# A change to a kernel

A Trainium2 kernel in Tile for eight cores. Each change is traced through the code before it is run; then its result is given, and at the end why.

## The inputs

From the reference program:

~~~python
kernel_name = 'mk_recurrent_d1_jaxref_r8_281d79'
~~~

The reference program's inputs, by name, type and shape, before any split over the cores:

~~~text
L0_attn_x: bfloat16 [16, 256, 128]
L0_attn_Wq: bfloat16 [128, 128]
L0_attn_Aq: bfloat16 [128, 8]
L0_attn_Bq: bfloat16 [8, 128]
L0_attn_Wk: bfloat16 [128, 128]
L0_attn_Ak: bfloat16 [128, 8]
L0_attn_Bk: bfloat16 [8, 128]
L0_attn_Wv: bfloat16 [128, 128]
L0_attn_Av: bfloat16 [128, 8]
L0_attn_Bv: bfloat16 [8, 128]
L0_attn_Wp: bfloat16 [128, 128]
L0_ffn_W1: bfloat16 [8, 128, 512]
L0_ffn_b1: bfloat16 [8, 512]
L0_ffn_W2: bfloat16 [8, 512, 128]
L0_ffn_b2: bfloat16 [8, 128]
L0_ffn_Wr: bfloat16 [128, 8]
L0_ffn_br: bfloat16 [8]
~~~

## The kernel

This version passes the check below.

~~~python
import contextlib
import numpy as np
import ml_dtypes
import concourse.bass as bass
import concourse.tile as tile
from concourse import mybir
from concourse.libnrt import PhysicalAddress, get_dma_mask_from_physical, logical_to_physical_core_id
BF = mybir.dt.bfloat16
F16 = mybir.dt.float16
F32 = mybir.dt.float32
ACTF = mybir.ActivationFunctionType
OP = mybir.AluOpType
AX = mybir.AxisListType
NEG = -1.0e30
MROW = 11
MSC = 64.0
CAP = 128
def input_shard_spec():
    return {"L0_attn_x": (("core_a", "core_b", "hbm"), None, None)}
def _bc(ap, axis, n):
    shape = list(ap.shape)
    shape[axis] = n
    return ap.broadcast_to(shape)
def _consts():
    ident = np.eye(128)
    k = np.arange(32)[:, None]
    c = np.arange(32)[None, :]
    u = np.arange(224)[None, :]
    tri1 = np.where((c > k) | (k == 31), NEG, 0.0)
    win1 = np.where(k == 31, u < 96, (u - 96 == k)).astype(np.float64)
    tri2 = np.where((k > c) | (k == 0), NEG, 0.0)
    win2 = np.where(k == 0, u >= 128, (u - 96 == k)).astype(np.float64)
    mc = np.tile(np.concatenate([tri1, tri2, win1, win2], axis=1), (4, 1))
    jt = np.zeros((128, 256))
    for p in range(128):
        if p % 32 in (8, 9, 10):
            jt[p] = np.arange(256)
        if p % 32 == MROW:
            jt[p] = MSC
    start = 2.0 ** (-(2.0 ** (-(4 - 3))))
    slopes = [np.float32(start * start**i) for i in range(16)]
    al = np.zeros((128, 4), np.float32)
    for g in range(4):
        for r in range(4):
            s = np.float32(slopes[4 * g + r])
            for k in range(3):
                part = np.float32(s.astype(ml_dtypes.bfloat16))
                al[32 * r + 8 + k, g] = -part
                s = np.float32(s - part)
    rank = np.tile(8.0 - np.arange(8), (128, 1))
    base = np.tile(float(CAP) * np.arange(8), (128, 1))
    before = np.arange(128)[:, None] < np.arange(128)[None, :]
    p = np.arange(128)[:, None]
    slot = np.concatenate([p + CAP * np.arange(8), CAP * p, CAP * p + CAP, 0 * p + CAP * np.arange(9)], axis=1)
    return (
        np.concatenate([ident, al, rank, base], axis=1).astype(ml_dtypes.bfloat16),
        np.concatenate([jt, mc, before], axis=1).astype(ml_dtypes.bfloat16),
        np.arange(8 * CAP)[None, :].astype(np.float16),
        slot.astype(np.float32),
    )
def kernel(tc, ins, outs):
    nc = tc.nc
    x_d = ins["L0_attn_x"]
    out = outs[0]
    ca_np, cb_np, ci_np, cs_np = _consts()
    ca_d = nc.inline_tensor(ca_np, name="ca")
    cb_d = nc.inline_tensor(cb_np, name="cb")
    ci_d = nc.inline_tensor(ci_np, name="ci")
    cs_d = nc.inline_tensor(cs_np, name="cs")
    with (
        tc.sbuf_pool(name="s", bufs=1) as s,
        tc.sbuf_pool(name="w", bufs=2) as w,
        tc.psum_pool(name="pa", bufs=2) as pa,
        tc.psum_pool(name="pf", bufs=1) as pf,
        tc.psum_pool(name="pg", bufs=1) as pg,
        tc.psum_pool(name="py", bufs=1) as py,
        tc.psum_pool(name="pm", bufs=1) as pm,
    ):
        x = s.tile([128, 2, 2, 128], BF, name="x")
        ca = s.tile([128, 148], BF, name="ca")
        cb = s.tile([128, 896], BF, name="cb")
        ci = s.tile([128, 8 * CAP], F16, name="ci")
        cs = s.tile([128, 19], F32, name="cs")
        la = s.tile([128, 3, 32], BF, name="la")
        lb = s.tile([128, 128], BF, name="lb")
        wqkv = s.tile([128, 3, 128], BF, name="wqkv")
        wp = s.tile([128, 128], BF, name="wp")
        wr = s.tile([128, 8], BF, name="wr")
        br = s.tile([128, 8], BF, name="br")
        b1 = s.tile([8, 512], BF, name="b1")
        bT = s.tile([128, 8, 4], BF, name="bT")
        nbT = s.tile([128, 8, 4], BF, name="nbT")
        cst = s.tile([128, 128], BF, name="cst")
        nots = s.tile([128, 512], F16, name="nots")
        w1 = s.tile([128, 8, 512], BF, name="w1")
        w2 = s.tile([128, 8, 4, 128], BF, name="w2")
        nc.vector.memset(la[:], 0.0)
        with tc.manual_schedule(engines={mybir.EngineType.SP, mybir.EngineType.Activation}):
            nc.sync.dma_start(out=x[:], in_=x_d[:, :, :].rearrange("b (p c) d -> p b c d", c=2))
            tiny = s.tile([128, 4], F32, name="tiny")
            tiny3 = s.tile([128, 4], F32, name="tiny3")
            nc.vector.memset(tiny[:], 1.0)
            nc.scalar.activation(tiny3[:], tiny[:], ACTF.Exp)
            A = [ins["L0_attn_A" + n] for n in "qkv"]
            W = [ins["L0_attn_W" + n] for n in "qkv"]
            nc.sync.dma_start(out=la[:, 0, 0:8], in_=A[0][:, :])
            nc.scalar.dma_start(out=la[:, 2, 0:8], in_=A[2][:, :])
            nc.sync.dma_start(out=la[:, 1, 0:8], in_=A[1][:, :])
            nc.scalar.dma_start(out=ca[:], in_=ca_d[:, :])
            nc.sync.dma_start(out=wqkv[:, 0], in_=W[0][:, :])
            nc.sync.dma_start(out=wqkv[:, 1], in_=W[1][:, :])
            nc.scalar.dma_start(out=wqkv[:, 2], in_=W[2][:, :])
            for i, n in enumerate("qkv"):
                nc.gpsimd.dma_start(out=lb[32 * i : 32 * i + 8, :], in_=ins["L0_attn_B" + n][:, :])
            nc.sync.dma_start(out=wr[:], in_=ins["L0_ffn_Wr"][:, :])
            nc.sync.dma_start(out=cb[:], in_=cb_d[:, :])
            nc.sync.dma_start(out=br[:], in_=_bc(ins["L0_ffn_br"][:].unsqueeze(0), 0, 128))
            nc.sync.dma_start(out=ci[:], in_=_bc(ci_d[:, :], 0, 128))
            nc.sync.dma_start(out=cs[:], in_=cs_d[:, :])
            nc.sync.dma_start(out=wp[:], in_=ins["L0_attn_Wp"][:, :])
            for h in range(2):
                es = slice(4 * h, 4 * h + 4)
                nc.sync.dma_start(out=w1[:, es], in_=ins["L0_ffn_W1"][es].rearrange("e d h -> d e h"))
                nc.sync.dma_start(out=w2[:, es], in_=ins["L0_ffn_W2"][es].rearrange("e (p c) d -> p e c d", c=4))
        ident = ca[:, 0:128]
        alb = ca[:, 128:132]
        rank = ca[:, 132:140]
        base = ca[:, 140:148]
        before = cb[:, 768:896]
        jt = cb[:, 0:256]
        tri = cb[:, 256:320].rearrange("p (m c) -> p m c", m=2)
        win = cb[:, 320:768].rearrange("p (m u) -> p m u", m=2)
        mhalf = s.tile([128, 4], F32, name="mhalf")
        wz = s.tile([128, 512], BF, name="wz")
        ones = s.tile([128, 128], BF, name="ones")
        every = [s.tile([128, 7, 256], BF, name=f"every{b}") for b in range(2)]
        nc.vector.memset(wz[:], 0.0)
        nc.gpsimd.memset(mhalf[:], -0.5)
        tiny2 = s.tile([128, 4], F32, name="tiny2")
        nc.gpsimd.tensor_tensor(tiny2[:], mhalf[:], mhalf[:], OP.mult)
        psel = s.tile([128, 16, 32], BF, name="psel")
        nc.vector.memset(psel[:], 0.0)
        nc.vector.memset(ones[:], 1.0)
        nc.vector.memset(every[0][:], 0.0)
        nc.vector.memset(every[1][:, 3:7], 0.0)
        nc.gpsimd.tensor_copy(psel[:, :, 0:8], ident.rearrange("p (h d) -> p h d", d=8))
        psel = psel[:].rearrange("p h d -> p (h d)")
        nm = [s.tile([128, 128], BF, name=f"nm{i}") for i in range(2)]
        v1 = s.tile([128, 4, 16, 9], F16, name="v1")
        pz = py.tile([128, 512], F32, name="pz", tag="y")
        def pre(n):
            for _ in range(n):
                nc.tensor.matmul(pz[:], wz[:, 0:128], wz[:], start=True, stop=True)
        pre(6)
        al = s.tile([128, 4], F32, name="al")
        st = s.tile([128, 4, 6], F32, name="st")
        mv = s.tile([128, 4, 2], F32, name="mv")
        ve = s.tile([128, 4], F32, name="ve")
        rstd = s.tile([128, 4], F32, name="rstd")
        xn = s.tile([128, 4, 128], F16, name="xn")
        xc = x[:].rearrange("p b c d -> p (b c) d")
        aT = s.tile([96, 128], BF, name="aT")
        xT = s.tile([128, 4, 128], BF, name="xT")
        we = s.tile([128, 3, 128], F16, name="we")
        wqT = s.tile([128, 512], F16, name="wqT")
        wkT = s.tile([128, 512], F16, name="wkT")
        wvT = s.tile([128, 128], F16, name="wvT")
        xnT = s.tile([128, 2, 256], F16, name="xnT")
        xnT2 = xnT[:].rearrange("d b t -> d (b t)")
        wpT = s.tile([128, 128], BF, name="wpT")
        mcs = s.tile([128, 4, 8], F32, name="mcs")
        lgc = s.tile([128, 4, 8], F32, name="lgc")
        lmx = s.tile([128, 4], F32, name="lmx")
        eqm = s.tile([128, 4, 8], F32, name="eqm")
        idx = s.tile([128, 4], BF, name="idx")
        oh = s.tile([128, 4, 8], BF, name="oh")
        pc = s.tile([128, 4, 8], F32, name="pc")
        sid = s.tile([128, 4], F32, name="sid")
        sidh = s.tile([128, 4], F16, name="sidh")
        sidb = s.tile([128, 512], F16, name="sidb")
        flag = s.tile([128, 1], mybir.dt.int32, name="flag")
        qT = [s.tile([128, 2, 256], F16, name=f"qT{g}") for g in range(4)]
        kT = [s.tile([128, 2, 256], F16, name=f"kT{g}") for g in range(4)]
        with tc.manual_schedule(
            engines={mybir.EngineType.PE, mybir.EngineType.DVE, mybir.EngineType.Activation, mybir.EngineType.Pool}
        ):
            for c in range(4):
                nc.vector.bn_stats(st[:, c], xc[:, c])
            for c in range(4):
                nc.vector.bn_aggr(mv[:, c], st[:, c])
            nc.vector.tensor_scalar(ve[:], mv[:, :, 1], 1e-5, None, OP.add)
            nc.gpsimd.tensor_tensor(rstd[:], ve[:], mhalf[:], OP.pow)
            nc.vector.tensor_copy(al[:], alb)
            paT = pf.tile([96, 128], BF, name="paT", tag="f")
            nc.tensor.transpose(paT[:], la[:].rearrange("p n r -> p (n r)"), ident)
            nc.scalar.activation(aT[:], paT[:], ACTF.Copy, scale=2.0)
            pt = pg.tile([128, 4, 128], BF, name="pt", tag="g")
            for c in range(4):
                nc.tensor.transpose(pt[:, c], xc[:, c], ident)
            nc.scalar.copy(xT[:], pt[:])
            pab = pa.tile([128, 2, 512], F32, name="pab", tag="a")
            pav = pm.tile([128, 128], F32, name="pav", tag="m")
            for i in range(3):
                dst = pab[:, i, 0:128] if i < 2 else pav[:]
                nc.tensor.matmul(dst, aT[32 * i : 32 * i + 8, :], lb[32 * i : 32 * i + 8, :], start=True, stop=True)
            pre(1)
            nc.vector.tensor_tensor(we[:, 0:2], pab[:, :, 0:128], wqkv[:, 0:2], OP.add)
            nc.vector.tensor_tensor(we[:, 2], pav[:], wqkv[:, 2], OP.add)
            pwq = pf.tile([128, 512], F32, name="pwq", tag="f")
            nc.tensor.matmul(pwq[:], we[:, 0], psel, start=True, stop=True)
            pwk = pg.tile([128, 512], F32, name="pwk", tag="g")
            nc.tensor.matmul(pwk[:], we[:, 1], psel, start=True, stop=True)
            prl = pa.tile([128, 2, 512], F32, name="prl", tag="a")
            rl = prl[:, 0, 0:40].rearrange("p (n e) -> p n e", e=8)
            for c in range(4):
                nc.tensor.matmul(rl[:, c], xT[:, c], wr[:], start=True, stop=True)
            nc.tensor.matmul(rl[:, 4], ones[:], wr[:], start=True, stop=True)
            for c in range(4):
                nc.vector.tensor_scalar(xn[:, c], xc[:, c], mv[:, c, 0:1], rstd[:, c : c + 1], OP.subtract, OP.mult)
            nc.vector.tensor_tensor(mcs[:], _bc(mv[:, :, 0:1], 2, 8), _bc(rl[:, 4:5], 1, 4), OP.mult)
            nc.vector.tensor_tensor(lgc[:], rl[:, 0:4], mcs[:], OP.subtract)
            ptn0 = py.tile([128, 2, 128], F32, name="ptn0", tag="y")
            ptn1 = pm.tile([128, 2, 128], F32, name="ptn1", tag="m")
            for c in range(2):
                nc.tensor.matmul(ptn0[:, c], xn[:, c], ident, start=True, stop=True)
            nc.tensor.matmul(ptn1[:, 1], xn[:, 3], ident, start=True, stop=True)
            nc.tensor.matmul(ptn1[:, 0], xn[:, 2], ident, start=True, stop=True)
            nc.scalar.activation(wqT[:], pwq[:], ACTF.Copy, scale=1.0 / np.sqrt(8.0))
            nc.scalar.copy(wkT[:], pwk[:])
            nc.scalar.copy(xnT[:, 0].rearrange("d (p c) -> d p c", c=2), ptn0[:].rearrange("d c p -> d p c"))
            nc.vector.tensor_copy(xnT[:, 1].rearrange("d (p c) -> d p c", c=2), ptn1[:].rearrange("d c p -> d p c"))
            nc.vector.tensor_tensor(lgc[:], lgc[:], _bc(rstd[:].unsqueeze(2), 2, 8), OP.mult)
            nc.vector.tensor_tensor(lgc[:], lgc[:], _bc(br[:].unsqueeze(1), 1, 4), OP.add)
            nc.vector.tensor_reduce(lmx[:], lgc[:], axis=AX.X, op=OP.max)
            nc.gpsimd.memset(v1[:], 1.0)
            nc.gpsimd.memset(every[1][:, 0:3], 0.0)
            for i in range(2):
                nc.gpsimd.memset(nm[i][:], 0.0)
            nc.gpsimd.memset(cst[:], 0.0)
            nc.gpsimd.memset(nots[:], 1.0)
            def qk(g, bq, bk):
                pq = bq[0].tile([128, 512], F32, name="pq", tag=bq[1])
                pk = bk[0].tile([128, 512], F32, name="pk", tag=bk[1])
                nc.tensor.matmul(pq[:], wqT[:, g * 128 : g * 128 + 128], xnT2, start=True, stop=True)
                nc.tensor.matmul(pk[:], wkT[:, g * 128 : g * 128 + 128], xnT2, start=True, stop=g == 0)
                if g > 0:
                    nc.tensor.matmul(pk[:], ident, _bc(jt.unsqueeze(1), 1, 2), start=False, stop=True)
                nc.scalar.activation(
                    qT[g][:].rearrange("p b t -> p (b t)"), pq[:], ACTF.Identity, bias=al[:, g : g + 1]
                )
                return pk
            def kadd(g, pk):
                pkv = pk[:].rearrange("p (b t) -> p b t", b=2)
                if g == 0:
                    nc.vector.tensor_tensor(kT[g][:], pkv, _bc(jt.unsqueeze(1), 1, 2), OP.add)
                elif g < 3:
                    nc.scalar.copy(kT[g][:], pkv)
                else:
                    nc.vector.tensor_copy(kT[g][:], pkv)
            rankb = _bc(rank.unsqueeze(1), 1, 4)
            kadd(0, qk(0, (pf, "f"), (pg, "g")))
            nc.vector.tensor_tensor(eqm[:], lgc[:], _bc(lmx[:].unsqueeze(2), 2, 8), OP.is_equal)
            nc.vector.tensor_tensor(eqm[:], eqm[:], rankb, OP.mult)
            nc.vector.tensor_reduce(idx[:], eqm[:], axis=AX.X, op=OP.max)
            nc.vector.tensor_tensor(oh[:], rankb, _bc(idx[:].unsqueeze(2), 2, 8), OP.is_equal)
            pk1 = qk(1, (py, "y"), (pm, "m"))
            pwv = pa.tile([128, 2, 512], F32, name="pwv", tag="a")
            nc.tensor.matmul(pwv[:, 0, 0:128], we[:, 2], ident, start=True, stop=True)
            pwp = pwv[:, 1, 64:128].bitcast(BF)
            nc.tensor.transpose(pwp, wp[:], ident)
            nc.scalar.copy(wvT[:], pwv[:, 0, 0:128])
            nc.scalar.activation(wpT[:], pwp, ACTF.Copy, scale=0.5)
            kadd(1, pk1)
        nc.sync.dma_start(out=bT[:], in_=ins["L0_ffn_b1"][:, :].rearrange("e (p c) -> p e c", c=4))
        nc.sync.dma_start(out=b1[:], in_=ins["L0_ffn_b1"][:, :])
        nc.gpsimd.tensor_scalar(nbT[:], bT[:], -1.0, None, OP.mult)
        nc.sync.dma_start(out=cst[32:40], in_=ins["L0_ffn_b2"][:, :])
        sel = s.tile([128, 4, 8 * CAP], F16, name="sel")
        selT = s.tile([128, 8, 512], F16, name="selT")
        xg = s.tile([128, 8 * CAP], F16, name="xg")
        Y = s.tile([128, 8, 128], BF, name="Y")
        yacc = {}
        b1v = b1[:].rearrange("e (p c) -> e p c", c=4)
        def positions():
            pp = pf.tile([128, 5, 8], F32, name="pp", tag="f")
            nc.tensor.matmul(pp[:, 0:4], before, oh[:], start=True, stop=False, skip_group_check=True)
            for k in range(1, 5):
                nc.tensor.matmul(pp[:, k:5], ones[:], oh[:, 0 : 5 - k], start=False, stop=k == 4, skip_group_check=True)
            return pp
        def slots(pp):
            nc.vector.scalar_tensor_tensor(
                pc[:], pp[:, 0:4], CAP - 2.0, _bc(base.unsqueeze(1), 1, 4), OP.min, OP.add
            )
            nc.vector.tensor_reduce(flag[:], pp[:, 4], axis=AX.X, op=OP.max)
            nc.vector.tensor_tensor(pc[:], pc[:], oh[:], OP.mult)
        def slot_ids():
            nc.vector.tensor_reduce(sid[:], pc[:], axis=AX.X, op=OP.add)
            nc.vector.tensor_copy(sidh[:], sid[:])
        def bcast_slots():
            ps = pf.tile([128, 2, 2, 128], F32, name="psid", tag="f")
            for c in range(4):
                nc.tensor.matmul(
                    ps[:, c // 2, c % 2], _bc(sidh[:, c : c + 1], 1, 128), ident, start=True, stop=True
                )
            nc.scalar.copy(sidb[:].rearrange("d (b p c) -> d b c p", b=2, c=2), ps[:])
        def vproj():
            ps = pg.tile([128, 4, 128], F32, name="pv", tag="g")
            for c in range(4):
                nc.tensor.matmul(ps[:, c], xnT2[:, c * 128 : c * 128 + 128], wvT[:], start=True, stop=True)
            nc.scalar.copy(v1[:, :, :, 0:8], ps[:].rearrange("p c (h d) -> p c h d", d=8))
        def select(c):
            nc.vector.tensor_scalar(sel[:, c], ci[:], sid[:, c : c + 1], None, OP.is_equal)
        def selectT(eng, e):
            eng.tensor_scalar(selT[:, e], sidb[:], cs[:, e : e + 1], None, OP.is_equal)
        def absent():
            lt = w.tile([8, 512], F16, name="lt", bufs=1)
            nc.gpsimd.tensor_scalar(lt[:], sidb[0:8], cs[0:8, 8:9], None, OP.is_lt)
            nc.gpsimd.tensor_scalar(nots[0:8], sidb[0:8], cs[0:8, 9:10], None, OP.is_ge)
            nc.gpsimd.tensor_tensor(nots[0:8], nots[0:8], lt[:], OP.add)
        def gather(h, cs_):
            if 0 in cs_:
                yacc["x"] = (pf, py)[h].tile([128, 512], F32, name="pxg", tag="fy"[h])
            ps = yacc["x"]
            cols = slice(512 * h, 512 * h + 512)
            for c in cs_:
                nc.tensor.matmul(ps[:], xn[:, c], sel[:, c, cols], start=c == 0, stop=c == 3)
            if 3 not in cs_:
                return
            nc.scalar.copy(xg[:, cols], ps[:])
        hs = {}
        def up(e):
            ps = pf.tile([128, 4, 128], F32, name="ph", tag="f")
            w1v = w1[:, e].rearrange("d (p c) -> d p c", c=4)
            for c in range(4):
                nc.tensor.matmul(ps[:, c], w1v[:, :, c], xg[:, CAP * e : CAP * e + CAP], start=True, stop=True)
            h = w.tile([128, 4, 128], BF, name="h", bufs=3)
            nc.scalar.copy(h[:, :, CAP - 1], bT[:, e])
            n = CAP - 1
            nc.vector.tensor_tensor(h[:, :, 0:n], ps[:, :, 0:n], _bc(nbT[:, e].unsqueeze(2), 2, n), OP.max)
            hs[e] = h
        def down(e):
            q, i = divmod(e, 4)
            if i == 0:
                yacc["g"] = pg.tile([128, 4, 128], F32, name="pY", tag="g")
            ps = yacc["g"]
            for c in range(4):
                nc.tensor.matmul(ps[:, i], hs[e][:, c], w2[:, e, c], start=c == 0, stop=c == 3)
            if i == 3:
                nc.scalar.copy(Y[:, 4 * q : 4 * q + 4], ps[:])
                for k in range(2):
                    r0 = 8 * k + 4 * q
                    nc.sync.dma_start(out=cst[r0 : r0 + 4], in_=Y[CAP - 2 + k : CAP - 1 + k, 4 * q : 4 * q + 4])
        def unsort(e):
            if e == 0:
                yacc["y"] = py.tile([128, 512], F32, name="yT", tag="y")
            nc.tensor.matmul(yacc["y"][:], Y[:, e], selT[:, e], start=e == 0, stop=False)
        def consts():
            nc.tensor.matmul(yacc["y"][:], cst[:], nots[:], start=False, stop=True)
        def dense():
            yT = yacc["y"]
            nc.tensor.matmul(yT[:], wz[:, 0:128], wz[:], start=True, stop=False, skip_group_check=True)
            with tc.For_i(0, 8) as e:
                ge = w.tile([128, 512], F16, name="ge", bufs=1)
                xm = w.tile([128, 512], F16, name="xm", bufs=1)
                lo, hi = cs[:, bass.ds(e + 10, 1)], cs[:, bass.ds(e + 11, 1)]
                nc.vector.tensor_scalar(ge[:], sidb[:], lo, None, OP.is_ge)
                nc.vector.scalar_tensor_tensor(ge[:], sidb[:], hi, ge[:], OP.is_lt, OP.mult)
                nc.vector.tensor_tensor(xm[:], ge[:], xnT2, OP.mult)
                w1v = w1[:, bass.ds(e, 1)].rearrange("d o (p c) -> d (o p) c", c=4)
                for c in range(4):
                    ps = pf.tile([128, 512], F32, name="phd", tag="f")
                    nc.tensor.matmul(ps[:], w1v[:, :, c], xm[:], start=True, stop=False)
                    nc.tensor.matmul(ps[:], b1v[:, :, c], _bc(ident[0:8, bass.ds(e, 1)], 1, 512), start=False, stop=True)
                    h = w.tile([128, 512], BF, name="hd", bufs=2)
                    nc.scalar.activation(h[:], ps[:], ACTF.Relu)
                    w2v = w2[:, bass.ds(e, 1), c].rearrange("d o p -> d (o p)")
                    nc.tensor.matmul(yT[:], w2v, h[:], start=False, stop=False, skip_group_check=True)
            nc.vector.memset(cst[0:16], 0.0)
        mx = [s.tile([128, 4, 4, 3], F32, name=f"mx{b}") for b in range(2)]
        def rows(n):
            b, m = divmod(n, 8)
            return b, m // 2, (m % 2) ^ (m // 4)
        def masks(S, k, r, m):
            rg = slice(32 * r, 32 * r + 32)
            for blk in range(4):
                dg = S[:, k].rearrange("p (n c) -> p n c", c=128)[:, 0:4:2, 32 * blk : 32 * blk + 32]
                yield dg, win[rg, m, 96 - 32 * blk : 224 - 32 * blk], _bc(tri[rg, m : m + 1], 1, 2)
        def s1(n):
            b, g, rr = rows(n)
            S = pa.tile([128, 2, 512], F32, name="S", tag="a")
            ops = []
            for k in range(2):
                r = 2 * rr + k
                q = qT[g][32 * r : 32 * r + MROW, b]
                kk = kT[g][32 * r : 32 * r + MROW, b]
                ops.append([
                    (S[:, k, 128:384], q[:, 128:256], kk[:, 0:256]),
                    (S[:, k, 0:128], q[:, 0:128], kk[:, 0:128]),
                    *masks(S, k, r, 0),
                ])
            return S, ops
        def emit(lists):
            for t, step in enumerate(zip(*lists)):
                for dst, lh, rh in step:
                    nc.tensor.matmul(dst, lh, rh, start=t == 0, stop=t == len(lists[0]) - 1, skip_group_check=True)
        def rowmax(n, S):
            b, g, rr = rows(n)
            nc.vector.tensor_reduce(
                mx[b][:, g, 2 * rr : 2 * rr + 2, :],
                S[:, :, 0:384].rearrange("p k (n c) -> p k n c", c=128),
                axis=AX.X,
                op=OP.max,
            )
        def fold(n):
            b, g, rr = rows(n)
            m = mx[b][:, g, 2 * rr : 2 * rr + 2]
            t = nm[n % 2]
            nc.vector.tensor_copy(t[:, 0:2], m[:, :, 0])
            nc.vector.tensor_tensor(t[:, 2:4], m[:, :, 1], m[:, :, 2], OP.max)
        mts = {}
        NDMA = 14
        sel4 = s.tile([128, 4], F16, name="sel4")
        nc.gpsimd.tensor_scalar(sel4[:], ident[:, 0:4], MSC, None, OP.mult)
        def fold_b(n):
            b, g, rr = rows(n)
            if "m" not in yacc:
                yacc["m"] = pm.tile([128, 512], F32, name="mall", tag="m")
            ps = yacc["m"][:, 384:448].bitcast(BF)
            nc.tensor.transpose(ps, nm[n % 2][:], ident)
        def fold_c(n):
            b, g, rr = rows(n)
            ps = yacc["m"][:, 384:448].bitcast(BF)
            mt = w.tile([128, 128], F16, name="mT", bufs=4)
            nc.scalar.activation(mt[:], ps, ACTF.Copy, scale=-1.0 / MSC)
            if n < NDMA:
                p0 = 64 * rr + MROW
                for q in range(2):
                    nc.sync.dma_start(
                        out=qT[g][p0 : p0 + 33 : 32, b, 128 * q : 128 * q + 128], in_=mt[2 * q : 2 * q + 2, :]
                    )
            else:
                mts[n] = mt
        o = s.tile([128, 2, 2, 128], BF, name="o")
        oT = s.tile([128, 2, 256], BF, name="oT")
        pend = {}
        po = {}
        def s2(n):
            b, g, rr = rows(n)
            S = pa.tile([128, 2, 512], F32, name="S", tag="a")
            hi = MROW + 1 if n < NDMA else MROW
            ops = []
            for k in range(2):
                r = 2 * rr + k
                q = qT[g][32 * r : 32 * r + hi, b]
                kk = kT[g][32 * r : 32 * r + hi, b]
                ops.append([
                    (S[:, k, 0:256], kk[:, 0:128], q[:, 0:256]),
                    (S[:, k, 256:384], kk[:, 128:256], q[:, 128:256]),
                    *masks(S, k, r, 1),
                ])
            return S, ops
        def submax(n, S):
            if n >= NDMA:
                for k in range(2):
                    for blk in range(3):
                        c = k if blk == 0 else 2 + k
                        nc.tensor.matmul(
                            S[:, k, 128 * blk : 128 * blk + 128],
                            _bc(sel4[:, c : c + 1], 1, 128),
                            mts[n][:],
                            start=False,
                            stop=False,
                            skip_group_check=True,
                        )
        def probs(n, S):
            P = w.tile([128, 2, 384], F16, name="P", bufs=3)
            nc.scalar.activation(P[:], S[:, :, 0:384], ACTF.Exp)
            pend[n] = P
        def pv(n):
            b, g, rr = rows(n)
            P = pend.pop(n)
            if n % 8 == 0:
                bank = pg.tile([128, 288], F32, name="po1", tag="g") if b else yacc["m"]
                po[b] = bank[:, 0:288].rearrange("p (q h d) -> p q h d", q=2, h=16)
            p = po[b]
            for k in range(2):
                hh = 4 * g + 2 * rr + k
                nc.tensor.matmul(p[:, 0, hh], P[:, k, 0:128], v1[:, 2 * b, hh], start=True, stop=True, skip_group_check=True)
                nc.tensor.matmul(p[:, 1, hh], P[:, k, 128:256], v1[:, 2 * b, hh], start=True, stop=False, skip_group_check=True)
                nc.tensor.matmul(p[:, 1, hh], P[:, k, 256:384], v1[:, 2 * b + 1, hh], start=False, stop=True, skip_group_check=True)
        def norm(b, h0, h1):
            p = po[b][:, :, h0:h1]
            rc = w.tile([128, 2, 16], F32, name="rc")
            r = rc[:, :, 0 : h1 - h0]
            nc.vector.reciprocal(r, p[:, :, :, 8])
            nc.vector.tensor_tensor(
                o[:, b].rearrange("p q (h d) -> p q h d", d=8)[:, :, h0:h1],
                p[:, :, :, 0:8],
                _bc(r.unsqueeze(3), 3, 8),
                OP.mult,
            )
        def norm_b(b):
            pt = pf.tile([128, 2, 128], BF, name="poT", tag="f")
            for qb in range(2):
                nc.tensor.transpose(pt[:, qb], o[:, b, qb], ident)
            nc.vector.tensor_copy(oT[:, b], pt[:].rearrange("d q t -> d (q t)"))
        th = s.tile([128, 512], F32, name="th")
        gT = s.tile([128, 2, 256], BF, name="gT")
        gt = s.tile([128, 2, 2, 128], BF, name="gt")
        def gate():
            yT = yacc["y"]
            nc.scalar.activation(th[:], yT[:], ACTF.Tanh, scale=0.5)
            nc.vector.scalar_tensor_tensor(gT[:].rearrange("d b t -> d (b t)"), th[:], 1.0, yT[:], OP.add, OP.mult)
        def gate_b():
            pt = py.tile([128, 2, 2, 128], BF, name="pgt", tag="y")
            for b in range(2):
                gv = gT[:, b].rearrange("d (p c) -> d p c", c=2)
                for c in range(2):
                    nc.tensor.transpose(pt[:, b, c], gv[:, :, c], ident)
            nc.vector.tensor_copy(gt[:], pt[:])
        res = s.tile([128, 2, 2, 128], BF, name="res")
        def final(b):
            ps = pf.tile([128, 2, 128], F32, name="pao", tag="f")
            ov = oT[:, b].rearrange("d (p c) -> d p c", c=2)
            for c in range(2):
                nc.tensor.matmul(ps[:, c], ov[:, :, c], wpT[:], start=True, stop=True)
            t = w.tile([128, 2, 128], BF, name="t")
            nc.vector.tensor_tensor(t[:], ps[:], gt[:, b], OP.mult)
            nc.vector.tensor_tensor(res[:, b], t[:], x[:, b], OP.add)
        def send(cc, b):
            for arm in tc.SwitchCoreId([mybir.EngineType.Pool], n=256):
                base = arm.logical - arm.logical % 8
                rank_ = arm.logical % 8
                phys0 = logical_to_physical_core_id(base, arm.node_id_4) % 128
                if rank_ == 0:
                    inc = 0
                    for r in range(1, 8):
                        ph = logical_to_physical_core_id(base + r, arm.node_id_4) % 128
                        inc += bin(get_dma_mask_from_physical(ph, phys0)).count("1")
                    if b == 0:
                        cc.wait_entry_barrier(synchronizes=[e[:] for e in every])
                    cc.wait_inc(cc.sems[b], inc, acquire=[every[b][:]])
                else:
                    me = int(arm) % 128
                    pa0 = PhysicalAddress.from_phys(phys0)
                    cc.remote_dma(
                        every[b][:, rank_ - 1],
                        res[:, b].rearrange("p c d -> p (c d)"),
                        remote_sem=cc.sems[b],
                        pid=pa0.pnc,
                        routing_id=pa0.rid,
                        dma_engine_mask=get_dma_mask_from_physical(me, phys0),
                    )
        SK = 4
        N = 16
        def warm(n, pool=None):
            tag = "y" if pool is None else "f" if pool is pf else "g"
            pz = (pool or py).tile([128, 512], F32, name="pzw", tag=tag)
            for _ in range(n):
                nc.tensor.matmul(pz[:], wz[:, 0:128], wz[:], start=True, stop=True)
        UNSORT = {10: (0,), 11: (1,), 12: (2, 3), 13: (4, 5), 14: (6, 7)}
        ENG = {mybir.EngineType.PE, mybir.EngineType.DVE, mybir.EngineType.Activation, mybir.EngineType.Pool}
        with tc.collective(replica_groups=[list(range(8))], shared_outs=[e[:] for e in every], sems=2) as cc:
            with contextlib.ExitStack() as part:
                part.enter_context(tc.manual_schedule(engines=ENG))
                for i in range(N):
                    j = i - SK
                    if i == 1:
                        Sa = S_1
                    else:
                        Sa, ops = s1(i)
                        Sb = None
                        if j >= 0:
                            Sb, ops2 = s2(j)
                            ops = ops + ops2
                        emit(ops)
                    if i == 0:
                        S_1, ops = s1(1)
                        emit(ops)
                        pp = positions()
                        warm(3)
                    if i == 2:
                        warm(2)
                    if i >= 1:
                        fold_b(i - 1)
                    if i == 1:
                        warm(2)
                    rowmax(i, Sa)
                    if i == 0:
                        slots(pp)
                    if i == 1:
                        slot_ids()
                        select(0)
                    if i == 2:
                        select(2)
                    fold(i)
                    if j >= 0:
                        probs(j, Sb)
                    if i >= 1:
                        fold_c(i - 1)
                    if i == 1:
                        select(1)
                        vproj()
                    if i == 2:
                        select(3)
                        bcast_slots()
                        kadd(2, qk(2, (py, "y"), (pg, "g")))
                        for e in range(8):
                            selectT(nc.gpsimd, e)
                        absent()
                    if i == 3:
                        gather(0, (0, 1, 2, 3))
                    if i == 4:
                        kadd(3, qk(3, (py, "y"), (pg, "g")))
                    if i == 5:
                        gather(1, (0, 1))
                    if i == 6:
                        gather(1, (2, 3))
                    if i == 8:
                        over = nc.values_load(flag[0:1, 0:1])
                    if 4 <= i < 12:
                        up(i - 4)
                    for e in UNSORT.get(i, ()):
                        unsort(e)
                    if 12 < i < N - 1:
                        warm(1, pf)
                    if 5 <= i < 13:
                        down(i - 5)
                    if j - 1 >= 0:
                        pv(j - 1)
                    if i == 14:
                        part.close()
                        with tc.If(over >= CAP - 1):
                            dense()
                        part.enter_context(tc.manual_schedule(engines=ENG))
                    if i == 15:
                        consts()
                        warm(2, pf)
                        norm(0, 0, 16)
                        gate()
                S12, ops = s2(12)
                emit(ops)
                fold_b(15)
                pv(11)
                probs(12, S12)
                fold_c(15)
                warm(1, pf)
                S13, ops = s2(13)
                emit(ops)
                probs(13, S13)
                norm_b(0)
                gate_b()
                S14, ops = s2(14)
                emit(ops)
                submax(14, S14)
                probs(14, S14)
                pv(12)
                norm(1, 0, 8)
                final(0)
                S15, ops = s2(15)
                emit(ops)
                submax(15, S15)
                probs(15, S15)
                pv(13)
                pv(14)
                warm(1, pf)
                pv(15)
                norm(1, 8, 16)
                norm_b(1)
                final(1)
            for b in range(2):
                send(cc, b)
        orow = out[:, :, :].rearrange("b (p c) d -> p b (c d)", c=2)
        nc.sync.dma_start(out=orow[:, 0:1], in_=res[:, 0:1].rearrange("p b c d -> p b (c d)"))
        nc.sync.dma_start(out=orow[:, 2:16:2], in_=every[0][:])
        nc.scalar.dma_start(out=orow[:, 1:2], in_=res[:, 1:2].rearrange("p b c d -> p b (c d)"))
        nc.scalar.dma_start(out=orow[:, 3:9:2], in_=every[1][:, 0:3])
        nc.sync.dma_start(out=orow[:, 9:16:2], in_=every[1][:, 3:7])
~~~

## The check

Each version is built for the chip and then run in the instruction-level simulator with its race detector on. The run must end, and the outputs must be finite and agree with the reference within bounds. A version can fail by a data race, a semaphore race, a deadlock, NaN or inf, wrong values, a read of memory that it has not written, or a refusal by the build. The simulator fills memory that was never written with NaN and refuses most reads of bytes that still belong to an earlier tile. Tile gives a tile its slot at its first write; tiles of one tag take their slots in the order in which the code first writes them, while other ready work may be reordered; a deadlock over slots is found when the kernel is built.

## Change 1, to the kernel above

~~~diff
--- before.py
+++ after.py
@@ -51,7 +51,9 @@
     base = np.tile(float(CAP) * np.arange(8), (128, 1))
     before = np.arange(128)[:, None] < np.arange(128)[None, :]
     p = np.arange(128)[:, None]
-    slot = np.concatenate([p + CAP * np.arange(8), CAP * p, CAP * p + CAP, 0 * p + CAP * np.arange(9)], axis=1)
+    never = 1e6 * (p % 8 >= 4)
+    lo = CAP * (p // 8 * 4 + p % 4) + never
+    slot = np.concatenate([p + CAP * np.arange(8), lo, lo + CAP, 0 * p + CAP * np.arange(9)], axis=1)
     return (
         np.concatenate([ident, al, rank, base], axis=1).astype(ml_dtypes.bfloat16),
         np.concatenate([jt, mc, before], axis=1).astype(ml_dtypes.bfloat16),
@@ -90,6 +92,7 @@
         b1 = s.tile([8, 512], BF, name="b1")
         bT = s.tile([128, 8, 4], BF, name="bT")
         nbT = s.tile([128, 8, 4], BF, name="nbT")
+        b1f = s.tile([128, 8], F32, name="b1f")
         cst = s.tile([128, 128], BF, name="cst")
         nots = s.tile([128, 512], F16, name="nots")
         w1 = s.tile([128, 8, 512], BF, name="w1")
@@ -253,10 +256,8 @@
                 pkv = pk[:].rearrange("p (b t) -> p b t", b=2)
                 if g == 0:
                     nc.vector.tensor_tensor(kT[g][:], pkv, _bc(jt.unsqueeze(1), 1, 2), OP.add)
-                elif g < 3:
+                else:
                     nc.scalar.copy(kT[g][:], pkv)
-                else:
-                    nc.vector.tensor_copy(kT[g][:], pkv)
             rankb = _bc(rank.unsqueeze(1), 1, 4)
             kadd(0, qk(0, (pf, "f"), (pg, "g")))
             nc.vector.tensor_tensor(eqm[:], lgc[:], _bc(lmx[:].unsqueeze(2), 2, 8), OP.is_equal)
@@ -274,6 +275,8 @@
         nc.sync.dma_start(out=bT[:], in_=ins["L0_ffn_b1"][:, :].rearrange("e (p c) -> p e c", c=4))
         nc.sync.dma_start(out=b1[:], in_=ins["L0_ffn_b1"][:, :])
         nc.gpsimd.tensor_scalar(nbT[:], bT[:], -1.0, None, OP.mult)
+        nc.gpsimd.tensor_copy(b1f[:], bT[:, :, 3])
+        nc.gpsimd.memset(bT[:, :, 3], 0.0)
         nc.sync.dma_start(out=cst[32:40], in_=ins["L0_ffn_b2"][:, :])
         sel = s.tile([128, 4, 8 * CAP], F16, name="sel")
         selT = s.tile([128, 8, 512], F16, name="selT")
@@ -313,10 +316,10 @@
         def selectT(eng, e):
             eng.tensor_scalar(selT[:, e], sidb[:], cs[:, e : e + 1], None, OP.is_equal)
         def absent():
-            lt = w.tile([8, 512], F16, name="lt", bufs=1)
-            nc.gpsimd.tensor_scalar(lt[:], sidb[0:8], cs[0:8, 8:9], None, OP.is_lt)
-            nc.gpsimd.tensor_scalar(nots[0:8], sidb[0:8], cs[0:8, 9:10], None, OP.is_ge)
-            nc.gpsimd.tensor_tensor(nots[0:8], nots[0:8], lt[:], OP.add)
+            lt = w.tile([16, 512], F16, name="lt", bufs=1)
+            nc.gpsimd.tensor_scalar(lt[:], sidb[0:16], cs[0:16, 8:9], None, OP.is_lt)
+            nc.gpsimd.tensor_scalar(nots[0:16], sidb[0:16], cs[0:16, 9:10], None, OP.is_ge)
+            nc.gpsimd.tensor_tensor(nots[0:16], nots[0:16], lt[:], OP.add)
         def gather(h, cs_):
             if 0 in cs_:
                 yacc["x"] = (pf, py)[h].tile([128, 512], F32, name="pxg", tag="fy"[h])
@@ -336,7 +339,8 @@
             h = w.tile([128, 4, 128], BF, name="h", bufs=3)
             nc.scalar.copy(h[:, :, CAP - 1], bT[:, e])
             n = CAP - 1
-            nc.vector.tensor_tensor(h[:, :, 0:n], ps[:, :, 0:n], _bc(nbT[:, e].unsqueeze(2), 2, n), OP.max)
+            nc.scalar.activation(h[:, 3, 0:n], ps[:, 3, 0:n], ACTF.Relu, bias=b1f[:, e : e + 1])
+            nc.vector.tensor_tensor(h[:, 0:3, 0:n], ps[:, 0:3, 0:n], _bc(nbT[:, e, 0:3].unsqueeze(2), 2, n), OP.max)
             hs[e] = h
         def down(e):
             q, i = divmod(e, 4)
@@ -345,11 +349,12 @@
             ps = yacc["g"]
             for c in range(4):
                 nc.tensor.matmul(ps[:, i], hs[e][:, c], w2[:, e, c], start=c == 0, stop=c == 3)
+            if i % 2 == 1:
+                nc.scalar.copy(Y[:, e - 1 : e + 1], ps[:, i - 1 : i + 1])
             if i == 3:
-                nc.scalar.copy(Y[:, 4 * q : 4 * q + 4], ps[:])
-                for k in range(2):
-                    r0 = 8 * k + 4 * q
-                    nc.sync.dma_start(out=cst[r0 : r0 + 4], in_=Y[CAP - 2 + k : CAP - 1 + k, 4 * q : 4 * q + 4])
+                nc.sync.dma_start(
+                    out=cst[8 * q : 8 * q + 8], in_=Y[CAP - 2 : CAP, 4 * q : 4 * q + 4],
+                )
         def unsort(e):
             if e == 0:
                 yacc["y"] = py.tile([128, 512], F32, name="yT", tag="y")
@@ -558,7 +563,7 @@
             pz = (pool or py).tile([128, 512], F32, name="pzw", tag=tag)
             for _ in range(n):
                 nc.tensor.matmul(pz[:], wz[:, 0:128], wz[:], start=True, stop=True)
-        UNSORT = {10: (0,), 11: (1,), 12: (2, 3), 13: (4, 5), 14: (6, 7)}
+        UNSORT = {i: (i - 7,) for i in range(7, 15)}
         ENG = {mybir.EngineType.PE, mybir.EngineType.DVE, mybir.EngineType.Activation, mybir.EngineType.Pool}
         with tc.collective(replica_groups=[list(range(8))], shared_outs=[e[:] for e in every], sems=2) as cc:
             with contextlib.ExitStack() as part:
~~~

### Trace

1. The diff in order.
 - `_consts`: columns 8 and 9 of `cs` become `lo` and `lo + CAP`, using `never`.
 - New tile `b1f` [128, 8] F32.
 - `kadd`: g == 3 moves from VectorE to ScalarE.
 - After the `bT` load: GpSimd copies `bT[:, :, 3]` into `b1f`, then zeroes that column.
 - `absent`: 8 rows become 16 (`lt`, `nots`).
 - `up`: chunk 3 of `h` comes from a ScalarE Relu with bias; VectorE keeps chunks 0..2.
 - `down`: `Y` is copied in pairs; one DMA per q fills `cst[8q:8q+8]`.
 - `UNSORT`: one expert per trip, i = 7..14 (PSUM tag "y").

2. `cs` shape. `p` is [128, 1], so `never`, `lo` and `lo + CAP` are [128, 1]. Columns total 8 + 1 + 1 + 9 = 19, matching `cs = s.tile([128, 19]...)`. `dense` reads `e + 10` and `e + 11`, still in the last block, and `selectT` reads columns 0..7. Both are unmoved.

3. Row layout of `cst` against `nots`. The DMA source `Y[126:128, 4q:4q+4]` runs partition 126 with four experts, then partition 127 with four. Destination row = 8q + 4k + i, with k = 0 for slot 126.
 Row 0 is k=0, e=0; row 4 is k=1, e=0; row 8 is k=0, e=4; row 15 is k=1, e=7.
 `lo` at p=0 is 0, at p=8 is 128·4 = 512, at p=11 is 128·7 = 896, so k=0 rows carry 128·e.
 At p=4..7 and 12..15, `p % 8 >= 4` adds 1e6. Slot ids are at most 896 + 126 = 1022, so `is_lt` gives 1, `is_ge` gives 0, and the sum is 1. That is what the slot-127 rows need. The scalar is F32, so 1e6 does not overflow in F16. The layouts agree.

4. Is the DMA with differing shapes acceptable? The destination is [8, 128] and the source [2, 4, 128], 1024 elements on each side. The earlier form was [4, 128] from [1, 4, 128], which also mapped one source partition's experts onto several destination partitions, though only a size-1 dim differed in rank there. As written, each side steps partitions in its leading dim only: the destination is 8 rows of 128, and the source is 2 partitions with 512 contiguous elements each. The Trainium skill's DMA page warns against an SBUF pattern whose later dim steps whole partitions; neither operand does so as written. Whether the builder demands equal dims beyond size 1 is not in the printed lines. A residual risk of refusal stays open.

5. Values in `up`. Chunks 0..2 hold max(z, -b) = relu(z + b) - b; chunk 3 now holds relu(z + b) directly, with `b1f[:, e] = bT[:, e, 3]`, matching b1[e, 4p+3]. `w1v[:, :, 3]` has the same (p c) split.
 Slot 127: `h[:, :, CAP - 1]` is copied from `bT[:, e]`, now 0 for chunk 3. So Y[127] is the correction for chunks 0..2 alone.
 Slot 126 is empty when `over` < 127, so z = 0. Y[126] is relu(b) - b over chunks 0..2 plus relu(b) for chunk 3.
 Present token: Y + Y[127] gives relu(z + b)·W2. Absent token: Y[126] + Y[127] gives relu(b)·W2. Both match the earlier sum.

6. Is `bT` zeroed too early? Order in code: the DMA writes `bT`; `nbT` reads all of it; `b1f` reads column 3; `memset(bT[:, :, 3], 0.0)`. All are tracked by Tile, and the `up` copies come later in code. The three are GpSimd instructions on the same 128 partitions, so each Q7 core meets only its own rows; the skill's stale-read warning concerns rows written by a different core. `nbT[..., 3]` is no longer read. `dense` uses `b1`, not `bT`, so the fallback keeps the true bias.

7. Operands in `up`. The Relu input is `ps[:, 3, 0:127]`, fp32 PSUM, with bias [128, 1] F32 in SBUF and output bf16 SBUF: legal for ScalarE. The VectorE form has `ps[:, 0:3, 0:127]` and `nbT[:, e, 0:3].unsqueeze(2)` broadcast to [128, 3, 127], shapes equal, with one PSUM input only. ScalarE and VectorE now both read the `ph` bank. Could they collide? The PSUM page says read against read on one bank × quadrant raises an error, but both go through one tracked tile, and Tile serializes same-bank pairs of engines. The three writes to `h` are disjoint: column 127, chunk 3, chunks 0..2; all 512 columns are covered before `down`.

8. `down` and `Y`, with e = i - 5. At i=6 (e=1), Y[0:2] is copied from `ps[:, 0:2]`; at i=8 Y[2:4]; at i=10 Y[4:6], where e=5 has slot i=1 of the second `pY`; at i=12 Y[6:8].
 The next matmul, `ps[:, 2]` with start at i=7, clears written bits over the bank but not data, and the first two groups are finished by `c == 3`. The copy and that matmul share a bank across engines and are serialized.
 The second `pY` at i=9 waits for the i=8 copy, which precedes it in code. The DMA follows the second pair's copy, so every `Y` byte it reads is written.

9. `UNSORT`. Within a trip unsort comes before `down`. unsort(0) at i=7 needs Y[0], copied at i=6. unsort(1) at i=8 needs the same pair. unsort(2) at i=9 needs i=8. unsort(4) at i=11 needs i=10. unsort(6) at i=13 and unsort(7) at i=14 need i=12. All sources precede their readers, so no read lands on unwritten `Y`.

10. Tag "y", one slot. `yT` is first written at i=7, three trips sooner. Who else needs "y" from there? qk(3) is at i=4; gather(1) opens at i=5 and its `nc.scalar.copy(xg...)` is at i=6, before `yT`. `warm` with the default pool runs only at i = 0, 1, 2; `warm(1, pf)` takes "f". `gate_b` takes "y" after `gate` reads `yT`. So no tile asks for the slot while `yT` lives. PE waits for `selT[:, 0]` from GpSimd, queued at i=2, whose inputs `sidb` and `cs` do not depend on later PE work. No cycle forms.
 unsort(7) still precedes the `If`, so `dense` restarts `yT` afterwards.

11. `kadd(3)` on ScalarE: it follows its own qT activation, reads the `pk` bank in "g", and is released before pY opens at i=5. ScalarE may read PSUM and write F16 to SBUF.

12. Remaining. `nots[0:16]` starts at partition 0; it is fully memset to 1.0 and then overwritten on 16 rows. `dense` clears `cst[0:16]`, the same 16 rows as the new DMAs; b2 at 32..39 stays. `b1f` costs 32 bytes per partition.

13. Weighing: no order or value fault was found. The riskiest new access is the [2, 4, 128] to [8, 128] DMA, whose row order is closed by `lo = CAP * (p // 8 * 4 + p % 4) + never`; only its shape acceptance is unproved. The next riskiest, the earlier `unsort`, is closed by `if i % 2 == 1`. The forecast is a pass.

Verdict before the run: it passes the check (chance of passing: 85 in 100).

### Result

The version passed the check.

## Why change 1 passed

A near version read memory that it had not written, or went out of bounds:

~~~text
concourse.bass_interp.WorkerFailure: Worker process crashed during simulation: 1 (exit code 1), 2 (exit code 1), 3 (exit code 1), 4 (exit code 1), 5 (exit code 1), 6 (exit code 1), 7 (exit code 1), 8 (exit code 1)
Worker 1 raised ValueError: cst_130: access pattern [[1024, 2], [1, 512]] at element offset 0, with 2-byte elements, spans bytes [0, 1024) of each partition, counted from the tensor's first byte there, but the tensor's bytes there are [0, 256). On trn2 a run past the end does not wrap into the next partition: it lands on whatever is allocated after the tensor in the same one. Keep the access inside the tensor, or allocate one tensor that covers the whole range
[cut]
~~~

From that version to this one:

~~~diff
--- before.py
+++ after.py
@@ -52,5 +52,7 @@
     before = np.arange(128)[:, None] < np.arange(128)[None, :]
     p = np.arange(128)[:, None]
-    slot = np.concatenate([p + CAP * np.arange(8), CAP * p, CAP * p + CAP, 0 * p + CAP * np.arange(9)], axis=1)
+    never = 1e6 * (p % 8 >= 4)
+    lo = CAP * (p // 8 * 4 + p % 4) + never
+    slot = np.concatenate([p + CAP * np.arange(8), lo, lo + CAP, 0 * p + CAP * np.arange(9)], axis=1)
     return (
         np.concatenate([ident, al, rank, base], axis=1).astype(ml_dtypes.bfloat16),
@@ -315,8 +317,8 @@
             eng.tensor_scalar(selT[:, e], sidb[:], cs[:, e : e + 1], None, OP.is_equal)
         def absent():
-            lt = w.tile([8, 512], F16, name="lt", bufs=1)
-            nc.gpsimd.tensor_scalar(lt[:], sidb[0:8], cs[0:8, 8:9], None, OP.is_lt)
-            nc.gpsimd.tensor_scalar(nots[0:8], sidb[0:8], cs[0:8, 9:10], None, OP.is_ge)
-            nc.gpsimd.tensor_tensor(nots[0:8], nots[0:8], lt[:], OP.add)
+            lt = w.tile([16, 512], F16, name="lt", bufs=1)
+            nc.gpsimd.tensor_scalar(lt[:], sidb[0:16], cs[0:16, 8:9], None, OP.is_lt)
+            nc.gpsimd.tensor_scalar(nots[0:16], sidb[0:16], cs[0:16, 9:10], None, OP.is_ge)
+            nc.gpsimd.tensor_tensor(nots[0:16], nots[0:16], lt[:], OP.add)
         def gather(h, cs_):
             if 0 in cs_:
@@ -352,6 +354,5 @@
             if i == 3:
                 nc.sync.dma_start(
-                    out=cst[0:16].rearrange("(k e) d -> k e d", k=2)[:, 4 * q : 4 * q + 4],
-                    in_=Y[CAP - 2 : CAP, 4 * q : 4 * q + 4],
+                    out=cst[8 * q : 8 * q + 8], in_=Y[CAP - 2 : CAP, 4 * q : 4 * q + 4],
                 )
         def unsort(e):
~~~

The place most likely to break is the DMA that fills `cst` with two kinds of rows for four experts at once. In this version `out=cst[8 * q : 8 * q + 8]` keeps the destination two-dimensional: eight partitions of 128 elements. The source `Y[CAP - 2 : CAP, 4 * q : 4 * q + 4]` steps partitions 126 and 127 in dim 0 and runs 512 elements inside each.

The near version wrote through `cst[0:16].rearrange("(k e) d -> k e d", k=2)[:, 4 * q : 4 * q + 4]`. With 128 elements per row, dim 0 then steps eight rows (1024) and the four expert rows merge into a run of 512. That is `[[1024, 2], [1, 512]]`: 1024 bytes per partition where `cst` has 256. The Trainium skill's DMA page gives the rule that only dim 0 chooses the partition; it and the message both say that a run past a row's end does not wrap.

The contiguous slice changes the row order to 8q + 4k + i. The `lo` and `never` lines and the 16-row `absent` follow it: rows 0..3 and 8..11 test 128·e, and rows 4..7 and 12..15 get `is_lt` 1 plus `is_ge` 0, hence 1.

The trace in hindsight. The forecast was right. Steps 3 and 4 decided it: the first matches the eight-row order to `lo`, the second shows that each side of the DMA steps partitions in dim 0 only. Step 4 left open whether the builder accepts [2, 4, 128] into [8, 128]; the pass settles that it does. Steps 7 and 8 rest on Tile's same-bank serialization for the `ph` and `pY` banks; the pass shows no conflict in the simulator, and the chip is not run.

To carry over. When one DMA fills several SBUF rows per source partition, check that the destination steps partitions only in dim 0, and when its row order changes, re-derive every table indexed by those rows.
